# A change to a kernel

A Trainium2 kernel in raw Bass. Each change is traced through the code before it is run; then its result is given, and at the end why.

## The inputs

From the reference program:

~~~python
kernel_name = 'mk_decoder_preln_d2_seqx_r8_1dfb91'
~~~

The reference program's inputs, by name, type and shape:

~~~text
x: float32 [8, 128, 128]
ctx_1024: float32 [8, 128, 128]
mask_Bx1xSxS2_ik1: int32 [8, 1, 128, 128]
L0_attn_W_in: float32 [128, 128]
L0_attn_W_val: float32 [128, 128]
L0_attn_W_q: float32 [128, 128]
L0_attn_W_mix: float32 [4, 128]
L0_attn_W_rout: float32 [128, 128]
L0_attn_W_up: float32 [128, 128]
L0_attn_W_gate: float32 [128, 128]
L0_attn_W_down: float32 [128, 128]
L0_attn_logit_decay: float32 [4, 32]
L0_attn_initial_state: float32 [4, 32]
L0_xattn_Wq: float32 [128, 128]
L0_xattn_bq: float32 [128]
L0_xattn_Wk: float32 [128, 128]
L0_xattn_bk: float32 [128]
L0_xattn_Wv: float32 [128, 128]
L0_xattn_bv: float32 [128]
L0_xattn_Wo: float32 [128, 128]
L0_xattn_bo: float32 [128]
L0_ffn_router_w: float32 [16, 128]
L0_ffn_bias: float32 [16]
L0_ffn_gate_w: float32 [16, 128, 128]
L0_ffn_up_w: float32 [16, 128, 128]
L0_ffn_down_w: float32 [16, 128, 128]
L0_ffn_sh_gate_w: float32 [128, 256]
L0_ffn_sh_up_w: float32 [128, 256]
L0_ffn_sh_down_w: float32 [256, 128]
L1_attn_lt_w_in: float32 [384, 128]
L1_attn_lt_b_in: float32 [384]
L1_attn_lt_w_out: float32 [128, 128]
L1_attn_lt_b_out: float32 [128]
L1_attn_st_w_in: float32 [384, 128]
L1_attn_st_b_in: float32 [384]
L1_attn_st_w_out: float32 [128, 128]
L1_attn_st_b_out: float32 [128]
L1_attn_protos: float32 [8, 128]
L1_attn_fus_w: float32 [128, 256]
L1_attn_fus_b: float32 [128]
L1_ffn_centroids: float32 [8, 128]
L1_ffn_W1: float32 [8, 128, 512]
L1_ffn_b1: float32 [8, 512]
L1_ffn_W2: float32 [8, 512, 128]
L1_ffn_b2: float32 [8, 128]
~~~

## The kernel

This version passes the check below. Parts that the changes do not touch are left out, as marked.

~~~python
from contextlib import ExitStack
import concourse.bass as bass
from concourse import mybir
F32 = mybir.dt.float32
F16 = mybir.dt.float16
BF16 = mybir.dt.bfloat16
I32 = mybir.dt.int32
ALU = mybir.AluOpType
ACT = mybir.ActivationFunctionType
X = mybir.AxisListType.X
B, S, D = 8, 128, 128
H, HD = 16, 8
# ... lines 13 to 22 left out
E0, E0ALL = 16, 18
E1, FC1 = 8, 4
HALF = 4
DEPTH = 3
# ... lines 27 to 31 left out
        self.kind, self.i, self.n, self.norm = kind, i, n, norm
def one(ap):
    return ap.rearrange("p a n -> p (a n)")
def program(nc, A, out):
    ctx = ExitStack()
    with ctx:
# ... lines 38 to 45 left out
        xnT_all = sb("xnT_all", [128, B * S])
        xnT = sb("xnT", [128, 2 * S])
        stats = sb("stats", [128, B, 6])
# ... lines 49 to 70 left out
        r_w = sb("r_w", [128, E0 + E1])
# ... lines 72 to 137 left out
        xT_hi = sb("xT_hi", [128, B * S], F16)
        xT_lo = sb("xT_lo", [128, B * S], F16)
# ... lines 140 to 151 left out
        bk4, bk5, bk6, bk7 = (pb(f"bk{n}", 512) for n in (4, 5, 6, 7))
# ... lines 153 to 157 left out
        AV = bk6[:, 0:H * 17].rearrange("p (h c) -> p h c", c=17)
# ... lines 159 to 165 left out
        ln_stats, ln_step, xn_done, xnT_ps, xnT_sb, x_done, x_end = (
            sem(n) for n in ("ln_stats", "ln_step", "xn_done", "xnT_ps", "xnT_sb", "x_done", "x_end"))
# ... lines 168 to 174 left out
        u_st, u_exp, u_phi_0, u_phi_d1, u_phi_a1, u_plo_d, u_plo_p, u_vhi, u_vlo, u_av, u_rsum, u_norm, u_ao = (
# ... lines 176 to 181 left out
        r_ps, r_low, r_exp, r_step, gT_ps, gT_sb, b2_ps, b2_add = (
            sem(n) for n in ("r_ps", "r_low", "r_exp", "r_step", "gT_ps", "gT_sb", "b2_ps", "b2_add"))
        x_hi, x_lo = sem("x_hi"), sem("x_lo")
        c_whi, c_wlo, c_gu, c_silu, c_act, c_ghi, c_glo, c_y, c_acc = (
            sem("c_" + n) for n in ("whi", "wlo", "gu", "silu", "act", "ghi", "glo", "y", "acc"))
# ... lines 187 to 194 stand in the diff
        OUT_D = 6
        def cross(i):
            return Pair("cross", i, 2 * i, None)
        def long(j):
            first = isinstance(j, int) and j == 0
            return Pair("long", j, UNITS_D if first else UNITS_D - 2 + 6 * j, 0 if first else 2 * j - 1)
        def segment(j):
            first = isinstance(j, int) and j == 0
            return Pair("segment", j, UNITS_D + 2 if first else UNITS_D + 6 * j, None)
        def given(j):
            last = isinstance(j, int) and j == B // 2 - 1
            return Pair("given", j, UNITS_D + 22 if last else UNITS_D + 8 + 6 * j, 7 if last else 2 * j + 2)
        def stacks_of(p):
            return (q_seg, k_seg, SPLIT_ROWS + BITS) if p.kind == "segment" else (q_stack, k_stack, SPLIT_ROWS)
        def parts(p, s):
            if p.kind == "given":
                return xn[:, 2 + s, :], ctx_tok[:, s, :], ctx_tok[:, s, :]
            return qkv[:, s, 0:D], qkv[:, s, D:2 * D], qkv[:, s, 2 * D:]
        def attention_b(engine, stage):
            stage(cross(0), None, None)
            stage(cross(1), cross(0), None)
# ... lines 216 to 223 stand in the diff
            stage(long(1), segment(0), long(0))
            stage(segment(1), long(1), segment(0))
            with engine.Fori(1, B // 2 - 1) as j:
                stage(given(j - 1), segment(j), long(j), late=segment(j - 1))
                stage(long(j + 1), given(j - 1), segment(j))
                stage(segment(j + 1), long(j + 1), given(j - 1))
            last = B // 2 - 1
# ... lines 231 to 238 stand in the diff
            return one(x_all[:, bass.ds(b, 1), :]) if not isinstance(b, int) else x_all[:, b, :]
        block = ctx.enter_context(nc.Block())
        @block.sync
        def _(sp):
# ... lines 243 to 252 left out
            sp.dma_start(r_w[:, :], A["r_w"]).then_inc(ld_wb, 16)
            sp.dma_start(r_bias[:, :], A["r_bias"].partition_broadcast(128)).then_inc(ld_wb, 16)
            sp.dma_start(b2_sb[:, :], A["b2"]).then_inc(ld_wb, 16)
            def load_ctx_t(i):
                sp.dma_start(ctxT[:, :, :], A["ctx_t"][bass.ds(i, 1)].rearrange("a d b s -> (a d) b s")
                             if not isinstance(i, int) else A["ctx_t"][i]).then_inc(ld_ctx_t, 16)
# ... lines 259 to 278 left out
            with sp.Fori(1, B // 2) as i:
                sp.wait_ge(u_vlo, UNITS_D + 4 + 6 * i)
# ... lines 281 to 287 left out
            sp.wait_ge(f_acc, 2 * E1)
# ... lines 289 to 291 left out
        def _(pool):
            def rsqrt(group, count, at=0):
                v, y, t, w = (a[:, 0:count] for a in (ln_var, guess, newton, halley))
                taken = [0]
                def step(op):
                    taken[0] += 1
                    op.then_inc(ln_step, 1)
                    pool.wait_ge(ln_step, LN_STEPS * group + taken[0])
                pool.wait_ge(ln_stats, 2 * group + 2)
                pool.sem_inc(wait_held_p, 1)
                step(pool.tensor_scalar(v, mv[:, at:at + count, 1], EPS, None, ALU.add))
                pool.sem_inc(wait_held_p, 1)
                step(pool.tensor_scalar(y.bitcast(I32), v.bitcast(I32), -0.5, RSQRT_BITS, ALU.mult, ALU.add))
                step(pool.tensor_tensor(t, y, y, ALU.mult))
                step(pool.tensor_tensor(w, v, t, ALU.mult))
                pool.sem_inc(wait_held_p, 1)
                step(pool.tensor_scalar(t, w, 0.375, -1.25, ALU.mult, ALU.add))
                step(pool.tensor_tensor(t, t, w, ALU.mult))
                pool.sem_inc(wait_held_p, 1)
                step(pool.tensor_scalar(t, t, 1.875, None, ALU.add))
                step(pool.tensor_tensor(y, t, y, ALU.mult))
                step(pool.tensor_tensor(t, y, y, ALU.mult))
                step(pool.tensor_tensor(w, v, t, ALU.mult))
                pool.sem_inc(wait_held_p, 1)
                step(pool.tensor_scalar(t, w, -0.5, 1.5, ALU.mult, ALU.add))
                step(pool.tensor_tensor(rstd[:, at:at + count], y, t, ALU.mult))
                assert taken[0] == LN_STEPS
            pool.memset(ones_f[:, :], 1.0).then_inc(ready, 1)
            pool.memset(ones_h[:, :], 1.0)
            rsqrt(0, 4)
            rsqrt(1, 4, at=4)
# ... lines 323 to 326 left out
            pool.memset(ranked[:, :, E0:], SENTINEL)
            pool.memset(ranked1[:, :, E1:], SENTINEL)
            pool.memset(comb[:, 0:E0ALL - E0, :], 1.0)
            pool.memset(k_seg[:, :, :].rearrange("p s (h c) -> p s h c", c=SLOT)[:, :, :, 30:32], MAX_SCALE)
            pool.wait_ge(ready, 2)
# ... lines 332 to 338 stand in the diff
                    rsqrt(LN_D + r.norm, 2)
                if q:
                    for s in range(2):
                        pool.wait_ge((u_phi_d1, u_phi_a1)[s], q.n + 2)
                        pool.tensor_tensor(p_lo[:, s, 1, :], probs[:, s, 1, :], p_hi[:, s, 1, :], ALU.subtract)\
                            .then_inc(u_plo_p, 1)
                if r and r.kind == "given":
                    rsqrt(LN_D + r.norm, 2, at=2)
                    pool.wait_ge(e_any, 3 * r.i + 3)
                    pool.tensor_tensor(rstd_any[:, 2:4], rstd[:, 2:4], mask_any[:, :, 1], ALU.mult).then_inc(e_q, 1)
                if p:
                    for s in range(2):
                        _, _, v = parts(p, s)
                        pool.wait_ge(u_vhi, p.n + s + 1)
                        pool.tensor_tensor(v_split[:, s, :, HD:2 * HD], heads(v), v_split[:, s, :, 0:HD],
                                           ALU.subtract).then_inc(u_vlo, 1)
                if r:
                    q_all, k_all, _ = stacks_of(r)
                    for s in range(2):
                        qq, kk, _ = parts(r, s)
                        qs = q_all[:, s, :].rearrange("p (h c) -> p h c", c=SLOT)
                        ks = k_all[:, s, :].rearrange("p (h c) -> p h c", c=SLOT)
                        pool.wait_ge(u_hi, r.n + s + 1)
                        pool.tensor_tensor(qs[:, :, 16:24], heads(qq), qs[:, :, 0:8], ALU.subtract)
                        pool.tensor_tensor(ks[:, :, 8:16], heads(kk), ks[:, :, 0:8], ALU.subtract).then_inc(u_lo, 1)
            attention_b(pool, stage)
            def weights_low(e, slot):
                pool.wait_ge(c_whi, e + 1)
                pool.tensor_tensor(w0_lo[:, slot, :], w0[:, slot, :], w0_hi[:, slot, :], ALU.subtract).then_inc(c_wlo, 1)
            def gated_low(n, k):
# ... lines 369 to 376 stand in the diff
                if k == 4:
                    weights_low(DEPTH, 0)
                gated_low(k, k)
# ... lines 380 to 388 left out
            attention_de(pool, stage)
            def weights1_low(e, slot):
                pool.wait_ge(f_whi, e + 1)
                pool.tensor_tensor(w1_lo[:, slot, :], w1[:, slot, 0:1024], w1_hi[:, slot, :], ALU.subtract).then_inc(f_wlo, 1)
            def hidden_low(n, k):
                for fc in range(2):
                    pool.wait_ge(f_hi, 4 * n + fc + 1)
                    pool.tensor_tensor(hid_lo[:, k % 2, fc, :], hid[:, k % 2, fc, :], hid_hi[:, k % 2, fc, :],
# ... lines 397 to 404 stand in the diff
                    weights1_low(2, 0)
            with pool.Fori(1, E1 // 2 - 1) as p:
                for k in range(4):
# ... lines 408 to 410 left out
            for k in range(4):
                hidden_low(2 * E1 - 4 + k, k)
                if k == 0:
                    weights1_low(E1 - 1, 1)
        @block.scalar
        def _(act):
# ... lines 417 to 422 stand in the diff
            act.activation(mix_e[:, :, :], mix_e[:, :, :], ACT.Exp).then_inc(a_exp, 1)
            act.wait_ge(ld_wa, 32)
            act.activation(decay[:, :], decay_in[:, 0:1], ACT.Sigmoid)
# ... lines 426 to 428 left out
            for k, (dst, banks) in enumerate(((cand, (bank_c, bank_d)), (local_gate, (bk4[:, :], bk5[:, :])))):
# ... lines 430 to 440 left out
            def probs_high(n, s):
                act.wait_ge(u_exp, 2 * n + 1)
                act.activation(p_hi[:, s, 0, :], probs[:, s, 0, :], ACT.Copy).then_inc(u_phi_0, 1)
                if s == 1:
                    act.wait_ge(u_exp, 2 * n + 2)
                    act.activation(p_hi[:, s, 1, :], probs[:, s, 1, :], ACT.Copy).then_inc(u_phi_a1, 2)
            def inputs(r):
                for s in range(2):
                    if r.kind != "given" and not (isinstance(r.n, int) and r.n == 0):
                        act.wait_ge(u_vlo, r.n)
                    if r.kind == "cross":
                        act.wait_ge(v_ps, r.n + s + 1)
                        act.activation(qkv[:, s, 2 * D:], bk6[:, 384:512], ACT.Copy).then_inc(v_sb, 1)
                    elif r.kind != "given":
                        act.wait_ge(qk_ps, 8 + 4 * r.i + (2 if r.kind == "segment" else 0) + s + 1)
                        act.activation(qkv[:, s, :], bk5[:, 0:384], ACT.Copy).then_inc(qkv_sb, 1)
            def stacks(n, s):
                act.wait_ge(u_stack_ps, n + 1)
                act.activation(qkT[:, s, :, :].rearrange("p a b -> p (a b)"), bk7h, ACT.Copy).then_inc(u_qkT, 1)
            def stacks_m(n, s):
                act.wait_ge(u_qm_ps, n + 1)
                act.activation(qmT[:, s, :, :].rearrange("p a b -> p (a b)"), bk7h[:, 0:512], ACT.Copy)\
                   .then_inc(u_qmT, 1)
            def evac_ao(count, kind):
                act.wait_ge(aoT_ps, count + 1)
                act.activation(aoT[:, kind, :, :].rearrange("p s t -> p (s t)"), bk4[:, 256:512], ACT.Copy)\
                   .then_inc(aoT_sb, 1)
            def outputs(q):
                if q.kind == "cross":
                    evac_ao(q.i, 0)
                elif q.kind == "long":
# ... lines 472 to 478 stand in the diff
                    act.wait_ge(d_long_ps, late.i + 1)
                    act.activation(longT[:, :, :].rearrange("p s t -> p (s t)"), bk5[:, 0:256], ACT.Identity,
                                   bias=lt_bo[:, 0:1]).then_inc(d_long, 1)
                if p:
                    stacks(p.n, 0)
                if q:
                    probs_high(q.n, 0)
                    exps(q.n + 1, 1)
                if late:
                    act.wait_ge(d_shT_ps, late.i + 1)
                    act.activation(shortT[:, :, :].rearrange("p s t -> p (s t)"), bk5[:, 256:512], ACT.Copy)\
                       .then_inc(d_shT, 1)
                if p:
                    stacks(p.n + 1, 1)
                if q:
# ... lines 494 to 499 stand in the diff
                    inputs(r)
                if p:
                    stacks_m(p.n + 1, 1)
                if q:
                    outputs(q)
            attention_b(act, stage)
            def weights_high(e, count, slot):
                act.wait_ge(ld_w0[slot], 16 * count)
# ... lines 508 to 521 stand in the diff
            def silu(n, k):
                act.wait_ge(c_gu, n + 1)
                act.activation(silu_h[:, k % DEPTH, :], GATE[k % DEPTH], ACT.Silu).then_inc(c_silu, 1)
            def gated_high(n, k):
                act.wait_ge(c_act, n + 1)
                act.activation(gated_hi[:, k % DEPTH, :], gated[:, k % DEPTH, :], ACT.Copy).then_inc(c_ghi, 1)
# ... lines 528 to 543 left out
            attention_de(act, stage)
            def weights1_high(e, count, slot):
                act.wait_ge(ld_w1[slot], 16 * count)
                if not (isinstance(e, int) and e < 2):
                    act.wait_ge(f_y, 2 * e - 2)
# ... lines 549 to 555 stand in the diff
            def gelu(n, k):
                for fc in range(FC1):
                    act.wait_ge(f_h, 4 * n + fc + 1)
                    act.activation(hid[:, k % 2, fc, :], (bank_a, bank_b, bank_c, bank_d)[fc], ACT.Gelu,
                                   bias=w1[:, k // 2, 1024 + fc:1025 + fc]).then_inc(f_gelu, 1)
            for k in range(4):
                gelu(k, k)
                if k == 2:
                    weights1_high(2, 2, 0)
                    for h in range(2):
                        act.wait_ge(gT_ps, h + 1)
                        act.activation(gatesT[:, h * 512:(h + 1) * 512], (bk6, bk7)[h][0:E1, :], ACT.Copy)\
                           .then_inc(gT_sb, 1)
            with act.Fori(1, E1 // 2 - 1) as p:
# ... lines 570 to 573 left out
            for k in range(4):
                gelu(2 * E1 - 4 + k, k)
                if k == 0:
                    weights1_high(E1 - 1, E1 // 2, 1)
        @block.tensor
        def _(pe):
            def transposes(dst, first, count, at=0):
                for k in range(count):
                    pe.wait_ge(xn_done, first + k + 1)
                    mm = pe.transpose(dst[:, k * 128:(k + 1) * 128], xn[:, at + k, :], ident[:, :])
                mm.then_inc(xnT_ps, 1)
# ... lines 585 to 592 left out
            for b in range(B):
                if b % HALF == 0:
                    pe.wait_ge(xnT_sb, b // HALF + 1)
# ... lines 596 to 663 left out
            def scores(p, q, s):
# ... lines 665 to 667 left out
                for half in range(2):
# ... lines 669 to 672 left out
                    heads(s, half, rows, lambda r, g: qkT[r, s, g, :], lambda r, g: qkT[r, s, 4 + g, :],
                          p.kind == "given", False).then_inc(u_s, 1)
# ... lines 675 to 683 left out
            def scores_T(q, s):
                n = q.n + s
                pe.wait_ge(u_qmT, n + 1)
                for half in range(2):
                    if s == 1:
                        pe.wait_ge(u_exp, 2 * n - 1 + half)
                    heads(s, half, SLOT, lambda r, g: qkT[r, s, 4 + g, :], lambda r, g: qmT[r, s, g, :],
                          q.kind == "given", True).then_inc(u_st, 1)
            def values(n, s):
                pe.wait_ge(u_vlo, n + 1)
                if s == 1:
                    pe.wait_ge(u_norm, n)
# ... lines 696 to 715 left out
            def inputs(r, q):
                if r.kind == "cross":
                    pe.wait_ge(ld_ctx_t, 16 * r.i + 16)
                    pe.wait_ge(xnT_sb, XT_B + r.i + 1)
                    for s in range(2):
# ... lines 721 to 731 left out
                        elif q:
                            pe.wait_ge(u_norm, q.n + 2)
# ... lines 734 to 736 left out
                elif r.kind in ("long", "segment"):
                    at, bias, count = (0, B_LT, 4 * r.i) if r.kind == "long" else (3, B_ST, 4 * r.i + 2)
                    pe.wait_ge(xnT_sb, XT_D + r.i + 1)
                    for s in range(2):
                        if s == 1:
                            pe.wait_ge(qkv_sb, count + s)
# ... lines 743 to 745 left out
                    if r.kind == "segment":
                        if q:
                            pe.wait_ge(u_norm, q.n + 2)
# ... lines 749 to 758 left out
            def outputs(r, q, late):
                if q.kind == "given":
                    return
                if late:
                    pe.wait_ge(x_done, OUT_D + late.i + 1)
# ... lines 764 to 767 left out
                if q.kind == "cross":
# ... lines 769 to 771 left out
                    for s in range(2):
                        add_bias(bk5[:, 128 * s:128 * s + 128], B_O, 128)
                        mm = pe.matmul(bk5[:, 128 * s:128 * s + 128], aoT[:, 0, s, :], wb[:, 5 * D:], start=False,
                                       stop=True, skip_group_check=True)
                    mm.then_inc(o_ps, 1)
            def late_projections(late, p):
                pe.wait_ge(aoT_sb, AO_D + 2 * late.i + 2)
                if p:
                    pe.wait_ge(qkv_sb, 4 * p.i + 4)
                pe.matmul(bk5[:, 0:256], wd[:, 6 * D:7 * D], aoT[:, 0, :, :].rearrange("p s t -> p (s t)"),
                          start=True, stop=True).then_inc(d_long_ps, 1)
                for s in range(2):
                    dst = bk4[:, 128 * s:128 * s + 128]
# ... lines 785 to 788 left out
            def late_transposes(late):
                pe.wait_ge(d_short, late.i + 1)
                pe.wait_ge(d_long, late.i + 1)
                for s in range(2):
                    mm = pe.transpose(bk5[:, 256 + 128 * s:384 + 128 * s], short[:, s, :], ident[:, :])
                mm.then_inc(d_shT_ps, 1)
            def late_fusion(late):
                pe.wait_ge(d_shT, late.i + 1)
                for s in range(2):
                    dst = bk4[:, 128 * s:128 * s + 128]
                    add_bias(dst, B_FUS, 128)
                    pe.matmul(dst, longT[:, s, :], wd[:, 8 * D:9 * D], start=False, stop=False,
                              skip_group_check=True)
# ... lines 802 to 808 stand in the diff
                    segments(p)
                if late:
                    late_projections(late, p)
                if p:
                    stack_T(p, q, 0)
                if q:
                    scores_T(q, 1)
                if late:
                    late_transposes(late)
                if p:
                    if p.kind == "given":
                        pe.wait_ge(e_mask, p.i + 1)
                    stack_T(p, q, 1)
                    scores(p, q, 0)
                if late:
                    late_fusion(late)
                if q:
                    values(q.n, 0)
# ... lines 827 to 832 stand in the diff
                    values(q.n + 1, 1)
                if r:
                    inputs(r, q)
# ... lines 836 to 854 stand in the diff
                    pe.wait_ge(c_wlo, e + 1)
                t = slice(h * 512, (h + 1) * 512)
                for bank, c in ((GATE[k % DEPTH], slice(0, 128)), (UP[k % DEPTH], slice(128, 256))):
                    pe.matmul(bank, w0_hi[:, slot, c], xT_hi[:, t], start=True, stop=False)
                    pe.matmul(bank, w0_lo[:, slot, c], xT_hi[:, t], start=False, stop=False)
                    mm = pe.matmul(bank, w0_hi[:, slot, c], xT_lo[:, t], start=False, stop=True)
                mm.then_inc(c_gu, 1)
            def down(n, k, first):
# ... lines 863 to 865 left out
                if not first:
                    pe.wait_ge(c_acc, n - 1)
                for b in range(HALF):
                    t = slice(b * 128, (b + 1) * 128)
                    dst, g_hi, g_lo = (bk4, bk5)[h][:, t], gated_hi[:, k % DEPTH, t], gated_lo[:, k % DEPTH, t]
                    pe.matmul(dst, g_hi, w0_hi[:, slot, 256:384], start=True, stop=False)
# ... lines 872 to 879 stand in the diff
            for k in range(2 * DEPTH):
                down(k, k, k < 2)
                gate_up((k + 3) // 2, k + 3, (k + 3) % (2 * DEPTH))
            with pe.Fori(1, E0ALL // DEPTH - 1) as p:
                for k in range(2 * DEPTH):
                    down(2 * DEPTH * p + k, k, False)
                    gate_up(DEPTH * p + (k + 3) // 2, 2 * DEPTH * p + k + 3, (k + 3) % (2 * DEPTH))
            last = 2 * E0ALL - 2 * DEPTH
            for k in range(2 * DEPTH):
                down(last + k, k, False)
# ... lines 890 to 903 stand in the diff
                    pe.wait_ge(f_wlo, e + 1)
                t = slice(h * 512, (h + 1) * 512)
                for fc in range(FC1):
                    if not (isinstance(n, int) and n == 0):
                        pe.wait_ge(f_gelu, 4 * n - 3 + fc)
                    bank, c = (bank_a, bank_b, bank_c, bank_d)[fc], slice(fc * 128, (fc + 1) * 128)
                    pe.matmul(bank, w1_hi[:, slot, c], xT_hi[:, t], start=True, stop=False)
                    pe.matmul(bank, w1_lo[:, slot, c], xT_hi[:, t], start=False, stop=False)
                    pe.matmul(bank, w1_hi[:, slot, c], xT_lo[:, t], start=False, stop=True).then_inc(f_h, 1)
            def mixed(n, k, first):
# ... lines 914 to 917 left out
                if not first:
                    pe.wait_ge(f_acc, n - 1)
                for b in range(HALF):
                    t = slice(b * 128, (b + 1) * 128)
                    dst = (bk4, bk5)[h][:, t]
                    for fc in range(FC1):
                        c = slice(512 + fc * 128, 512 + (fc + 1) * 128)
                        pe.matmul(dst, hid_hi[:, h, fc, t], w1_hi[:, slot, c], start=fc == 0, stop=False)
# ... lines 926 to 933 stand in the diff
                if k == 1:
                    pe.wait_ge(r_step, 2)
                    for b in range(B):
                        mm = pe.transpose((bk6, bk7)[b // HALF][0:E1, b % HALF * 128:b % HALF * 128 + 128],
                                          gates1[:, b, :], ident[:, :])
                        if b % HALF == HALF - 1:
                            mm.then_inc(gT_ps, 1)
                    for h in range(2):
                        pe.wait_ge(gT_sb, h + 1)
                        for b in range(HALF):
                            t = h * 512 + b * 128
                            mm = pe.matmul((bk6, bk7)[h][:, b * 128:(b + 1) * 128], gatesT[:, t:t + 128], b2_sb[:, :],
                                           start=True, stop=True)
                        mm.then_inc(b2_ps, 1)
            with pe.Fori(1, E1 // 2 - 1) as p:
                for k in range(4):
                    hidden(2 * p + (k + 1) // 2, 4 * p + k + 1, (k + 1) % 4)
                    mixed(4 * p + k, k, False)
            last = 2 * E1 - 4
            for k in range(4):
                if k < 3:
                    hidden(E1 - 2 + (k + 1) // 2, last + k + 1, k + 1)
# ... lines 956 to 964 stand in the diff
                dve.sem_inc(wait_held, 1)
# ... lines 966 to 971 stand in the diff
                    dve.tensor_scalar(xn[:, at + k, :], seq(first + k), mv[:, at + k, 0:1],
                                      scale[:, at + k:at + k + 1], ALU.subtract, ALU.mult).then_inc(xn_done, 1)
            dve.wait_ge(ld_x, 16)
            norm_stats(0, 4, 0)
            norm_stats(4, 4, 1, at=4)
            norm_apply(0, 4, 0)
            norm_apply(4, 4, 1, at=4)
# ... lines 979 to 983 left out
            dve.tensor_tensor(bias_lo[:, :], bias_in[:, :], bias_hi[:, :], ALU.subtract).then_inc(made, 1)
            mix = bk6[:, 0:B * NS].rearrange("p (b n) -> p b n", b=B)
# ... lines 986 to 997 left out
            dve.tensor_tensor(mix_e[:, :, :], mix, mix_m[:, :].unsqueeze(2).to_broadcast([128, B, NS]), ALU.subtract)\
# ... lines 999 to 1012 left out
            for b in range(B):
                t = slice(b * S, (b + 1) * S)
                dve.wait_ge(a_upd, b // HALF + 1)
# ... lines 1016 to 1028 left out
            for h in range(2):
                t = slice(h * 512, (h + 1) * 512)
                dve.wait_ge(a_rs, h + 1)
                dve.tensor_tensor(states[:, t], (bk6, bk7)[h][:, :], wg[:, t], ALU.mult).then_inc(a_read, 1)
            for h in range(2):
                xs = x_all[:, HALF * h:HALF * (h + 1), :].rearrange("p b d -> p (b d)")
                dve.wait_ge(a_out, h + 1)
                dve.tensor_tensor(xs, (bk4, bk5)[h][:, :], xs, ALU.add).then_inc(x_done, 1)
            dve.wait_ge(x_done, 2)
# ... lines 1038 to 1046 left out
            def maxima(p, s):
                n, (q_all, _, top) = p.n + s, stacks_of(p)
                for half in range(2):
                    dve.wait_ge(u_s, 2 * n + half + 1)
                    dve.tensor_reduce(smax[:, s, 8 * half:8 * half + 8],
                                      sc[half][:, :].rearrange("p (h k) -> p h k", k=S), X, ALU.max).then_inc(u_max, 1)
# ... lines 1053 to 1057 left out
                dve.scalar_tensor_tensor(slots[:, :, :, top + 1], m, -1.0 / MAX_SCALE, slots[:, :, :, top],
                                         ALU.mult, ALU.subtract).then_inc(u_m, 1)
# ... lines 1060 to 1066 left out
            def normalise(n, s):
# ... lines 1068 to 1073 left out
                dve.tensor_tensor(av_l[:, s, :, :], AV[:, :, HD:2 * HD], wide, ALU.mult).then_inc(u_norm, 1)
                dve.wait_ge(u_norm, n + 1)
                dve.tensor_tensor(heads_of(ao[:, s, :]), av_h[:, s, :, :], av_l[:, s, :, :], ALU.add).then_inc(u_ao, 1)
            def rotate(p):
                for s in range(2):
# ... lines 1079 to 1081 left out
                    dve.tensor_tensor(rope_s[:, s, :], bk5[:, 256:512], rope[:, 256:512], ALU.mult).then_inc(rope_rd, 1)
                    dve.wait_ge(rope_rd, n + 1)
                    dve.tensor_tensor(qkv[:, s, 0:2 * D], rope_c[:, s, :], rope_s[:, s, :], ALU.add).then_inc(rope_m, 1)
            def inputs_segment(p):
                i = p.i
                logits = bk6[:, 384:400].rearrange("p (s e) -> p s e", s=2)
# ... lines 1088 to 1090 left out
                dve.tensor_reduce(seg_m[:, :, 0], logits, X, ALU.max).then_inc(d_lx, 1)
                dve.wait_ge(d_lx, 9 * i + 1)
                dve.tensor_tensor(seg_c[:, :, :], logits, each(seg_m[:, :, 0]), ALU.is_equal).then_inc(d_lx, 1)
# ... lines 1094 to 1145 left out
            def outputs(q):
                if q.kind == "cross":
                    dve.wait_ge(o_ps, q.i + 1)
                    dve.tensor_tensor(both(q.i), of_pair(bk5), both(q.i), ALU.add).then_inc(x_done, 1)
                elif q.kind == "given":
# ... lines 1151 to 1164 stand in the diff
                if late:
                    dve.wait_ge(d_short_ps, late.i + 1)
                    for s in range(2):
                        op = dve.scalar_tensor_tensor(short[:, s, :], bk4[:, 128 * s:128 * s + 128], lone[:, s, 1:2],
                                                      lone_x[:, s, :], ALU.mult, ALU.add)
                    op.then_inc(d_short, 1)
                if p and p.kind == "segment":
                    if late:
                        dve.wait_ge(d_short, late.i + 1)
# ... lines 1174 to 1179 stand in the diff
                    if p:
                        dve.wait_ge(d_lx, 9 * r.i)
                    norm_apply(2 * r.i, 2, LN_D + r.norm)
                if p:
                    maxima(p, 0)
                if late:
                    dve.wait_ge(o_ps, OUT_B + late.i + 1)
                    dve.tensor_tensor(both(late.i), of_pair(bk4), both(late.i), ALU.add).then_inc(x_done, 1)
                if r and r.kind == "given":
                    dve.wait_ge(x_done, OUT_D + r.i + 1)
                    norm_stats(2 * r.i, 2, LN_D + r.norm, at=2)
                if q:
                    probs_parts(q.n + 1, 1)
                if r and r.kind == "given":
# ... lines 1194 to 1200 left out
                if p:
                    for s in range(2):
                        _, _, v = parts(p, s)
# ... lines 1204 to 1209 stand in the diff
                    inputs_segment(r)
                if q:
                    outputs(q)
                if r and r.kind == "given":
                    dve.wait_ge(e_q, r.i + 1)
                    norm_apply(2 * r.i, 2, LN_D + r.norm, at=2, scale=rstd_any)
                    dve.wait_ge(ld_ctx, 16 * r.i + 16)
                if r:
                    for s in range(2):
                        if r.kind == "cross":
                            dve.wait_ge(rope_m, r.n + s + 1)
                        elif r.kind == "given":
# ... lines 1222 to 1224 left out
                        if not (isinstance(r.n, int) and r.n == 0):
# ... lines 1226 to 1228 left out
                        segment_rows(r)
            dve.wait_ge(ready, 3)
            dve.wait_ge(made, 4)
# ... lines 1232 to 1247 stand in the diff
            def link(op):
                chain[0] += 1
                op.then_inc(chained, 1)
                dve.wait_ge(chained, CHAIN0 + chain[0])
            def top(k, values, rest, width):
# ... lines 1253 to 1259 left out
                link(dve.tensor_scalar(picked[:, :, 0:width], rest[:, :, 0:width], TAKEN, None, ALU.is_equal))
# ... lines 1261 to 1264 left out
            def add_experts(y, done, weights, e, n, k, first):
                dve.wait_ge(y, n + 1)
                if not first:
                    dve.wait_ge(done, n - 1)
                for b in range(HALF):
                    bb = HALF * (k % 2) + b
                    w = weights[:, e, bb:bb + 1] if isinstance(e, int) else one(weights[:, bass.ds(e, 1), bb:bb + 1])
                    op = dve.scalar_tensor_tensor(x_all[:, bb, :], (bk4, bk5)[k % 2][:, b * 128:(b + 1) * 128], w,
# ... lines 1273 to 1299 left out
            def route_ranked():
# ... lines 1301 to 1306 left out
                for b in range(B):
                    sel = g_sel[:, b, :].unsqueeze(2).to_broadcast([128, 4, 4])
                    r4 = ranked[:, b, 0:E0].rearrange("p (g c) -> p g c", c=4)
                    op = dve.tensor_tensor(r4, r4, sel, ALU.add)
                link(op)
            def route_weights():
                top(4, ranked, left, E0)
# ... lines 1314 to 1318 left out
                link(dve.tensor_tensor(comb[:, E0ALL - E0:, :].rearrange("p e b -> p b e"), sg[:, :, :],
                                       wsum[:, :].unsqueeze(2).to_broadcast([128, B, E0]), ALU.mult))
            dve.wait_ge(r_ps, 1)
            dve.tensor_scalar(sg[:, :, :], bk6[:, 0:B * E0].rearrange("p (b e) -> p b e", b=B), -88.0, None, ALU.max)\
# ... lines 1323 to 1325 left out
            for k, route in enumerate((route_scores, route_groups, route_ranked, route_weights)):
                route()
                add_experts(c_y, c_acc, comb, k // 2, k, k, k < 2)
                gate(k + 3, k + 3)
            for k in range(4, 6):
                add_experts(c_y, c_acc, comb, k // 2, k, k, False)
                gate(k + 3, k + 3)
            with dve.Fori(1, E0ALL // DEPTH - 1) as p:
                for k in range(2 * DEPTH):
                    add_experts(c_y, c_acc, comb, DEPTH * p + k // 2, 2 * DEPTH * p + k, k, False)
# ... lines 1336 to 1352 stand in the diff
            def split_hidden(n, k):
                for fc in range(FC1):
                    dve.wait_ge(f_gelu, 4 * n + fc + 1)
                    dve.tensor_copy(hid_hi[:, k % 2, fc, :], hid[:, k % 2, fc, :]).then_inc(f_hi, 1)
                dve.wait_ge(f_hi, 4 * n + 4)
                dve.tensor_tensor(hid_lo[:, k % 2, 2:4, :], hid[:, k % 2, 2:4, :], hid_hi[:, k % 2, 2:4, :],
                                  ALU.subtract).then_inc(f_lo_d, 1)
# ... lines 1360 to 1362 left out
            s1 = sg[:, :, 0:E1]
            link(dve.tensor_scalar(s1, s1, 1.0, None, ALU.add))
            link(dve.reciprocal(ranked1[:, :, 0:E1], s1))
            top(2, ranked1, left1, E1)
            link(dve.tensor_tensor(s1, ranked1[:, :, 0:E1], picked[:, :, 0:E1], ALU.mult))
            link(dve.tensor_reduce(wsum[:, :], s1, X, ALU.add))
            link(dve.reciprocal(wsum[:, :], wsum[:, :]))
            wide = wsum[:, :].unsqueeze(2).to_broadcast([128, B, E1])
            dve.tensor_tensor(gates1[:, :, :], s1, wide, ALU.mult).then_inc(r_step, 2)
            dve.tensor_tensor(comb1[:, :, :].rearrange("p e b -> p b e"), s1, wide, ALU.mult)
            for h in range(2):
                xs = x_all[:, HALF * h:HALF * (h + 1), :].rearrange("p b d -> p (b d)")
                dve.wait_ge(b2_ps, h + 1)
                op = dve.tensor_tensor(xs, (bk6, bk7)[h][:, :], xs, ALU.add)
# ... lines 1377 to 1380 left out
            with dve.Fori(1, E1 // 2) as p:
# ... lines 1382 to 1443 left out
~~~

## The check

Each version is built for the chip and then run in the instruction-level simulator with its race detector on. The run must end, and the outputs must be finite and agree with the reference within bounds. A version can fail by a data race, a semaphore race, a deadlock, NaN or inf, wrong values, a read of memory that it has not written, or a refusal by the build. The simulator fills memory that was never written with NaN and refuses most reads of bytes that still belong to an earlier tile.

## Change 1, to the kernel above

~~~diff
--- before.py
+++ after.py
@@ -187,8 +187,12 @@
         f_whi, f_wlo, f_h, f_gelu, f_hi, f_lo_p, f_lo_d, f_y, f_acc = (
             sem("f_" + n) for n in ("whi", "wlo", "h", "gelu", "hi", "lo_p", "lo_d", "y", "acc"))
         XN_B, XN_C, XN_D, XN_F = 8, 16, 24, 40
+        X_HI = {}
         XT_B, XT_C, XT_D, XT_F = 2, 6, 8, 12
         LN_B, LN_C, LN_D, LN_F = 2, 6, 8, 16
+        X_HI[LN_C], X_HI[LN_F] = 0, 2
+        XN_OF = {LN_C: XN_C, LN_F: XN_F}
+        XT_OF = {LN_C: XT_C, LN_F: XT_F}
         UNITS_D = 8
         AO_D = 4
         OUT_B = 4
@@ -216,8 +220,8 @@
             with engine.Fori(1, B // 2 - 1) as i:
                 stage(cross(i + 1), cross(i), cross(i - 1))
             last = B // 2 - 1
-            stage(None, cross(last), cross(last - 1))
-            stage(None, None, cross(last))
+            stage(None, cross(last), cross(last - 1), ahead=LN_C)
+            stage(None, None, cross(last), last=True)
         def attention_de(engine, stage):
             stage(long(0), None, None)
             stage(segment(0), long(0), None)
@@ -231,8 +235,8 @@
             stage(given(last - 1), segment(last), long(last), late=segment(last - 1))
             stage(None, given(last - 1), segment(last))
             stage(given(last), None, given(last - 1), late=segment(last))
-            stage(None, given(last), None)
-            stage(None, None, given(last))
+            stage(None, given(last), None, ahead=LN_F)
+            stage(None, None, given(last), last=True)
         B_QK, B_V, B_O = 0, 512, 640
         B_LT, B_ST, B_STO, B_FUS = 768, 1152, 1536, 1664
         def seq(b):
@@ -332,7 +336,9 @@
             pool.memset(k_stack[:, :, :].rearrange("p s (h c) -> p s h c", c=SLOT)[:, :, :, 24:26], MAX_SCALE)\
                 .then_inc(ready, 1)
             heads = lambda a: a.rearrange("p (h c) -> p h c", c=HD)
-            def stage(r, p, q, late=None):
+            def stage(r, p, q, late=None, ahead=None, last=False):
+                if ahead:
+                    rsqrt(ahead, 4, at=4)
                 if r and r.kind == "cross":
                     rsqrt(LN_B + r.i, 2)
                 if r and r.kind == "long":
@@ -369,8 +375,7 @@
                 pool.wait_ge(c_ghi, n + 1)
                 pool.tensor_tensor(gated_lo[:, k % DEPTH, :], gated[:, k % DEPTH, :], gated_hi[:, k % DEPTH, :],
                                    ALU.subtract).then_inc(c_glo, 1)
-            rsqrt(LN_C, 4)
-            rsqrt(LN_C + 1, 4, at=4)
+            rsqrt(LN_C + 1, 4)
             for e in range(DEPTH):
                 weights_low(e, e)
             for k in range(2 * DEPTH):
@@ -397,8 +402,7 @@
                                        ALU.subtract).then_inc(f_lo_p, 1)
             weights1_low(0, 0)
             weights1_low(1, 1)
-            rsqrt(LN_F, 4)
-            rsqrt(LN_F + 1, 4, at=4)
+            rsqrt(LN_F + 1, 4)
             for k in range(4):
                 hidden_low(k, k)
                 if k == 2:
@@ -417,6 +421,10 @@
             def evac_xT(dst, src, count):
                 act.wait_ge(xnT_ps, count)
                 act.activation(dst, src, ACT.Copy).then_inc(xnT_sb, 1)
+            def evac_parts(ffn, h):
+                t, bank = slice(h * 512, (h + 1) * 512), (bk4, bk5)[h][:, :]
+                evac_xT(xnT_all[:, t], bank, XT_OF[ffn] + h + 1)
+                act.activation(xT_hi[:, t], bank, ACT.Copy).then_inc(x_hi, 1)
             evac_xT(xnT_all[:, 0:512], bk4[:, :], 1)
             evac_xT(xnT_all[:, 512:1024], bk5[:, :], 2)
             act.wait_ge(a_sub, 1)
@@ -472,7 +480,7 @@
                     evac_ao(AO_D + 2 * q.i, 0)
                 elif q.kind == "segment":
                     evac_ao(AO_D + 2 * q.i + 1, 1)
-            def stage(r, p, q, late=None):
+            def stage(r, p, q, late=None, ahead=None, last=False):
                 if q:
                     exps(q.n, 0)
                 if late:
@@ -494,6 +502,8 @@
                     probs_high(q.n + 1, 1)
                 if p:
                     stacks_m(p.n, 0)
+                if ahead:
+                    evac_parts(ahead, 0)
                 if r and r.kind in ("cross", "long"):
                     evac_xT(xnT[:, :], bk4[:, 0:256], (XT_B if r.kind == "cross" else XT_D) + r.i + 1)
                 if r:
@@ -508,14 +518,9 @@
                 if not (isinstance(e, int) and e < DEPTH):
                     act.wait_ge(c_y, 2 * e - 4)
                 act.activation(w0_hi[:, slot, :], w0[:, slot, :], ACT.Copy).then_inc(c_whi, 1)
-            def evac_parts(count):
-                for h in range(2):
-                    t = slice(h * 512, (h + 1) * 512)
-                    evac_xT(xnT_all[:, t], (bk4, bk5)[h][:, :], count + h + 1)
-                    act.activation(xT_hi[:, t], (bk4, bk5)[h][:, :], ACT.Copy).then_inc(x_hi, 1)
             for e in range(DEPTH):
                 weights_high(e, 1, e)
-            evac_parts(XT_C)
+            evac_parts(LN_C, 1)
             act.wait_ge(r_low, 1)
             act.activation(sg[:, :, :], sg[:, :, :], ACT.Exp, scale=-1.0)\
                .then_inc(r_exp, 1)
@@ -549,7 +554,7 @@
                 act.activation(w1_hi[:, slot, :], w1[:, slot, 0:1024], ACT.Copy).then_inc(f_whi, 1)
             weights1_high(0, 1, 0)
             weights1_high(1, 1, 1)
-            evac_parts(XT_F)
+            evac_parts(LN_F, 1)
             act.wait_ge(r_low, 2)
             act.activation(sg[:, :, 0:E1], sg[:, :, 0:E1], ACT.Exp, scale=-1.0)\
                .then_inc(r_exp, 1)
@@ -802,7 +807,7 @@
                     mm = pe.matmul(dst, shortT[:, s, :], wd[:, 9 * D:10 * D], start=False, stop=True,
                                    skip_group_check=True)
                 mm.then_inc(o_ps, 1)
-            def stage(r, p, q, late=None):
+            def stage(r, p, q, late=None, ahead=None, last=False):
                 if q:
                     scores_T(q, 0)
                 if p and p.kind == "segment":
@@ -827,6 +832,8 @@
                 if p:
                     scores(p, q, 1)
                     stack_maxima(p, 0)
+                if ahead:
+                    transposes(bk4[:, :], XN_OF[ahead], 4, at=4)
                 if r:
                     normed(r)
                 if q:
@@ -836,19 +843,20 @@
                 if p:
                     stack_maxima(p, 1)
                 if q:
+                    if ahead:
+                        pe.wait_ge(x_hi, X_HI[ahead] + 1)
                     outputs(r, q, late)
             pe.wait_ge(ready, 3)
             pe.wait_ge(made, 4)
             pe.wait_ge(ld_wb, 7 * 16)
             attention_b(pe, stage)
-            transposes(bk4[:, :], XN_C, 4)
-            transposes(bk5[:, :], XN_C + 4, 4, at=4)
-            for b in range(B):
-                if b % HALF == 0:
-                    pe.wait_ge(xnT_sb, XT_C + b // HALF + 1)
-                mm = pe.matmul(bk6[:, E0 * b:E0 * (b + 1)], xnT_all[:, b * S:(b + 1) * S], r_w[:, 0:E0],
-                               start=True, stop=True)
-            mm.then_inc(r_ps, 1)
+            def logits(ffn, h, weights, width):
+                pe.wait_ge(xnT_sb, XT_OF[ffn] + h + 1)
+                for b in range(HALF * h, HALF * (h + 1)):
+                    mm = pe.matmul(bk6[:, width * b:width * (b + 1)], xnT_all[:, b * S:(b + 1) * S], weights,
+                                   start=True, stop=True)
+                if h == 1:
+                    mm.then_inc(r_ps, 1)
             def gate_up(e, n, k):
                 slot, h = k // 2 % DEPTH, k % 2
                 if h == 0:
@@ -872,8 +880,12 @@
                     pe.matmul(dst, g_hi, w0_lo[:, slot, 256:384], start=False, stop=False)
                     mm = pe.matmul(dst, g_lo, w0_hi[:, slot, 256:384], start=False, stop=True)
                 mm.then_inc(c_y, 1)
+            logits(LN_C, 0, r_w[:, 0:E0], E0)
+            pe.wait_ge(x_lo, 1)
+            gate_up(0, 0, 0)
+            transposes(bk5[:, :], XN_C + 4, 4)
+            logits(LN_C, 1, r_w[:, 0:E0], E0)
             pe.wait_ge(x_lo, 2)
-            gate_up(0, 0, 0)
             gate_up(0, 1, 1)
             pe.wait_ge(r_low, 1)
             gate_up(1, 2, 2)
@@ -890,14 +902,6 @@
                 if k < DEPTH:
                     gate_up((last + k + 3) // 2, last + k + 3, k + 3)
             attention_de(pe, stage)
-            transposes(bk4[:, :], XN_F, 4)
-            transposes(bk5[:, :], XN_F + 4, 4, at=4)
-            for b in range(B):
-                if b % HALF == 0:
-                    pe.wait_ge(xnT_sb, XT_F + b // HALF + 1)
-                mm = pe.matmul(bk6[:, E1 * b:E1 * (b + 1)], xnT_all[:, b * S:(b + 1) * S], r_w[:, E0:],
-                               start=True, stop=True)
-            mm.then_inc(r_ps, 1)
             def hidden(e, n, k):
                 slot, h = k // 2, k % 2
                 if h == 0:
@@ -926,8 +930,12 @@
                         pe.matmul(dst, hid_hi[:, h, fc, t], w1_lo[:, slot, c], start=False, stop=False)
                         mm = pe.matmul(dst, hid_lo[:, h, fc, t], w1_hi[:, slot, c], start=False, stop=fc == FC1 - 1)
                 mm.then_inc(f_y, 1)
+            logits(LN_F, 0, r_w[:, E0:], E1)
+            pe.wait_ge(x_lo, 3)
+            hidden(0, 0, 0)
+            transposes(bk5[:, :], XN_F + 4, 4)
+            logits(LN_F, 1, r_w[:, E0:], E1)
             pe.wait_ge(x_lo, 4)
-            hidden(0, 0, 0)
             for k in range(4):
                 hidden((k + 1) // 2, k + 1, (k + 1) % 4)
                 mixed(k, k, k < 2)
@@ -956,9 +964,9 @@
                 mixed(last + k, k, False)
         @block.vector
         def _(dve):
-            def norm_stats(first, count, group, at=0):
+            def norm_stats(first, count, group, at=0, early=0):
                 dve.sem_inc(wait_held, 1)
-                for k in range(count):
+                for k in range(early, count):
                     op = dve.bn_stats(stats[:, at + k, :], seq(first + k))
                 op.then_inc(ln_stats, 1)
                 dve.wait_ge(ln_stats, 2 * group + 1)
@@ -966,6 +974,10 @@
                 for k in range(count):
                     op = dve.bn_aggr(mv[:, at + k, :], stats[:, at + k, :])
                 op.then_inc(ln_stats, 1)
+            def early_stats(first, count):
+                dve.sem_inc(wait_held, 1)
+                for k in range(count):
+                    dve.bn_stats(stats[:, k, :], seq(first + k))
             def norm_apply(first, count, group, at=0, scale=rstd):
                 dve.wait_ge(ln_step, LN_STEPS * group + LN_STEPS)
                 for k in range(count):
@@ -1151,14 +1163,28 @@
                     for s in range(2):
                         dve.wait_ge(u_ao, q.n + s + 1)
                         dve.tensor_tensor(seq(2 * q.i + s), ao[:, s, :], seq(2 * q.i + s), ALU.add).then_inc(x_end, 1)
+            def low_part(ffn, h):
+                t = slice(h * 512, (h + 1) * 512)
+                dve.wait_ge(x_hi, X_HI[ffn] + h + 1)
+                dve.tensor_tensor(xT_lo[:, t], xnT_all[:, t], xT_hi[:, t], ALU.subtract).then_inc(x_lo, 1)
             def both(i):
                 return x_all[:, bass.ds(2 * i, 2), :] if not isinstance(i, int) else x_all[:, 2 * i:2 * i + 2, :]
             def of_pair(bank):
                 return bank[:, 0:256].rearrange("p (s d) -> p s d", s=2)
-            def stage(r, p, q, late=None):
+            def stage(r, p, q, late=None, ahead=None, last=False):
+                if ahead == LN_C:
+                    dve.wait_ge(x_done, 4)
+                if ahead:
+                    norm_stats(0, 4, ahead, at=4)
+                if last:
+                    if q.kind == "cross":
+                        dve.wait_ge(x_done, 5)
+                    else:
+                        dve.wait_ge(x_end, 6)
+                    early_stats(4, 2)
                 if r and r.kind == "cross":
                     norm_stats(r.n, 2, LN_B + r.i)
-                if r and r.kind == "long":
+                if r and r.kind == "long" and not (isinstance(r.i, int) and r.i == 0):
                     norm_stats(2 * r.i, 2, LN_D + r.norm)
                 if p and p.kind == "segment":
                     counts(p)
@@ -1174,6 +1200,8 @@
                     alone(p)
                 if q:
                     probs_parts(q.n, 0)
+                if ahead:
+                    norm_apply(0, 4, ahead, at=4)
                 if r and r.kind == "cross":
                     norm_apply(r.n, 2, LN_B + r.i)
                 if r and r.kind == "long":
@@ -1204,6 +1232,8 @@
                         if p.kind == "cross":
                             dve.wait_ge(v_sb, p.n + s + 1)
                         dve.tensor_copy(v_split[:, s, :, 0:HD], heads_of(v)).then_inc(u_vhi, 1)
+                if ahead:
+                    low_part(ahead, 0)
                 if r and r.kind == "cross":
                     rotate(r)
                 if r and r.kind == "segment":
@@ -1232,16 +1262,9 @@
             dve.wait_ge(ld_wb, 7 * 16)
             attention_b(dve, stage)
             dve.wait_ge(x_done, 2 + B // 2)
-            def low_parts(count):
-                for h in range(2):
-                    t = slice(h * 512, (h + 1) * 512)
-                    dve.wait_ge(x_hi, count + h + 1)
-                    dve.tensor_tensor(xT_lo[:, t], xnT_all[:, t], xT_hi[:, t], ALU.subtract).then_inc(x_lo, 1)
-            norm_stats(0, 4, LN_C)
-            norm_stats(4, 4, LN_C + 1, at=4)
-            norm_apply(0, 4, LN_C)
-            norm_apply(4, 4, LN_C + 1, at=4)
-            low_parts(0)
+            norm_stats(4, 4, LN_C + 1, early=2)
+            norm_apply(4, 4, LN_C + 1)
+            low_part(LN_C, 1)
             chain = [0]
             chained = rope_m
             CHAIN0 = 8
@@ -1336,17 +1359,18 @@
                     gate(2 * DEPTH * p + k + 3, k + 3)
             last = 2 * E0ALL - 2 * DEPTH
             for k in range(2 * DEPTH):
+                if k == 2 * DEPTH - 1:
+                    dve.wait_ge(c_acc, last + k)
+                    norm_stats(0, 2, LN_D)
                 add_experts(c_y, c_acc, comb, (last + k) // 2, last + k, k, False)
                 if k < DEPTH:
                     gate(last + k + 3, k + 3)
             dve.wait_ge(c_acc, 2 * E0ALL)
             attention_de(dve, stage)
             dve.wait_ge(x_end, B)
-            norm_stats(0, 4, LN_F)
-            norm_stats(4, 4, LN_F + 1, at=4)
-            norm_apply(0, 4, LN_F)
-            norm_apply(4, 4, LN_F + 1, at=4)
-            low_parts(2)
+            norm_stats(4, 4, LN_F + 1, early=2)
+            norm_apply(4, 4, LN_F + 1)
+            low_part(LN_F, 1)
             dve.wait_ge(r_ps, 2)
             dve.tensor_scalar(sg[:, :, 0:E1], bk6[:, 0:B * E1].rearrange("p (b e) -> p b e", b=B), -88.0, None, ALU.max)\
                .then_inc(r_low, 1)
~~~

### Trace

1. Hunks in order.
 - Constants: adds `X_HI`, `XN_OF`, `XT_OF`.
 - Schedules: the last two stages of each attention gain `ahead=LN_C/LN_F` and `last=True`.
 - Pool: `rsqrt(ahead, 4, at=4)` opens the ahead stage; only `rsqrt(LN_C + 1, 4)` and `rsqrt(LN_F + 1, 4)` remain afterwards.
 - ACT: `evac_parts(ffn, h)` per half; half 0 (bk4 to `xnT_all`, `xT_hi`) moves into the ahead stage.
 - PE: half-0 transposes into bk4 in the ahead stage, a wait on `x_hi` before `outputs`, `logits` per half into bk6, first `gate_up`/`hidden` before the second half.
 - DVE: `early` statistics, `early_stats`, `low_part` per half, first `norm_stats(0, 2, LN_D)` moved into the last expert trips.

2. Does the group count of `ln_stats` stay in order? Cross groups are 2 to 5. `cross(3)` is normalised in the trip i=2, before the ahead stage takes group 6, which waits for 13 and 14. Group 7 follows (15, 16). `norm_stats(0, 2, LN_D)` is group 8 and waits 17, after group 7. Given(3) is group 15, taken one stage before group 16. Pool takes the same sequence, so `ln_step` agrees.

3. Are the rows of x final when read? `x_done` is 2 before attention B; cross(0) and cross(1) raise it to 4 by trip i=2, and `dve.wait_ge(x_done, 4)` covers rows 0 to 3. The last stage waits 5, which cross(2) gives in the ahead stage, then reads rows 4 and 5. In the second attention given(0) and given(1) finish in the loop, and given(2) in `stage(given(last), None, given(last - 1), ...)`, so `x_end` is 6 for rows 4 and 5. For rows 0 to 3 there is no direct wait, but later DVE work, such as the `u_norm` update that `dve.wait_ge(u_norm, n + 1)` waits for, lies behind those writes in the queue the Trainium skill calls strict FIFO.

4. Moved LN_D statistics: at k = 5 the wait is `c_acc >= last + 5`, so trip k=4, which writes half 0, has finished. Rows 0 and 1 are in half 0 and trip 5 touches rows 4 to 7. Closed.

5. Slots. The ahead half uses `stats`, `mv`, `rstd` and `xn` 4 to 7; given uses 2 and 3, long uses 0 and 1. `early_stats` fills `stats` 0 and 1, and `early=2` fills 2 and 3 with rows 6 and 7. All four are written before `bn_aggr`, and the wait on the last one's increment separates them.

6. Transpose counts. `xn_done`: 8 + 8 = 16 before LN_C; the two halves give 20 and 24 = `XN_D`. The second attention adds 16, reaching 40 = `XN_F`. `xnT_ps` goes 6, 7, 8 and then 12, 13, 14. `x_hi` goes 1, 2, 3, 4 and `x_lo` follows. The waits 1, 2, 3, 4 on PE match.

7. Is bk4 free in the ahead stage of attention B? The transposes cover columns 0 to 511, and `aoT` uses 256 to 511. The matmul in the prior `outputs` consumes `aoT`, ACT's evacuation having come first. The new `aoT` write is behind `pe.wait_ge(x_hi, X_HI[ahead] + 1)`, after ACT's two reads of bk4. In the second attention the ahead stage has q None, so no `outputs` follows there, and `mixed` first writes bk4 behind `x_lo >= 4`. Closed.

8. Could the new order after attention B deadlock? PE `gate_up(0, 0, 0)` needs `c_whi` and `c_wlo`. ACT runs `weights_high` before `evac_parts(LN_C, 1)`. Pool needs only DVE's group 7 statistics before `weights_low`. DVE reaches those without the half-1 transposes. No cycle.

9. The removed block carried a dependency. Formerly the first logits waited `xnT_sb` for a half normalised after `dve.wait_ge(x_end, B)`, hence after all of DVE's attention reads. Now `logits(ffn, 0, ...)` waits `XT_OF[ffn] + 1`, which ACT gives in the ahead stage, before the last stage. What else keeps bk6 free? `AV = bk6[:, 0:H * 17]` is columns 0 to 271.

10. Case LN_C: 16-wide logits for four batches write bk6 columns 0 to 63. The last stage has q = cross(3). PE's `outputs` for cross transposes `ao` and uses `aoT`, whose producer `u_ao` comes after the AV reads in `normalise`. The aoT and `o_ps` work thus places PE behind the AV reads. The waits themselves are in the left-out lines 764 to 771, but this data dependency is that of the unchanged code. Closed.

11. Case LN_F: the last stage has q = given(3), and PE's `outputs` begins `if q.kind == "given": return`. No wait comes from it. By numbers: given(3) has n = 8 + 22 = 30, units 30 and 31. PE runs `values(31, 1)`, which waits `u_vlo >= 32` and `u_norm >= 31`; that second wait proves only that unit 30's AV was read. PE then writes unit 31 into AV. With r, p and late None, nothing follows in the stage.

12. Next on PE: `logits(LN_F, 0, r_w[:, E0:], E1)`. Its wait is `xnT_sb >= 13`, met one stage earlier by ACT's `evac_parts(ahead, 0)`. It writes bk6 columns 0 to 31 with `start=True`. Unit 31's AV is read by DVE in `normalise`, for example `dve.tensor_tensor(av_l[:, s, :, :], AV[:, :, HD:2 * HD], wide, ALU.mult).then_inc(u_norm, 1)`, which raises `u_norm` to 32. No printed PE wait asks for 32 before the logits. `x_lo >= 3` comes after half-0 logits, and low_part half 0 also ran in the ahead stage. `f_wlo` comes in `hidden`, later still.

13. Could an indirect order close it? `r_w` and `xnT_all` half 0 are ready early. `u_vlo` is a Pool event before the values. The DVE read itself must follow unit 31's matmul, so no event prior to that matmul can order the read before the logits. Only a PE wait placed after `values(31, 1)` could, and the only one printed is the already met `xnT_sb`. The tail of `values` is left out; it is unchanged and no printed line suggests a wait there. The logits columns overlap heads 0 and 1 of AV, and the Trainium skill makes a TensorE write beside a VectorE read in one bank and quadrant a collision even at other columns.

14. Remaining half-1 work: `transposes(bk5, XN_F + 4, 4)` waits `xn_done >= 45`, behind DVE's `x_end >= 8`, so it is ordered. The second half of logits is likewise ordered.

15. Forecast: the counts hold and no deadlock appears. The fault is the first logits of the second feed-forward, a PE write to bk6 with nothing ordering it against DVE's last AV read. Wrong values could follow, but the race detector would meet the unordered pair first.

Verdict before the run: it fails with a data race (chance of passing: 8 in 100).

### Result

The version failed with a data race.

~~~text
PsumBankConflict: PSUM bank conflict (core 0): DVE READ(bk6) and the earlier PE WRITE(bk6) both use PSUM bank 6, partitions 0-31, and nothing orders them: the earlier instruction is PE instruction #3414 and engine DVE is only synchronized with PE instructions through #3410.
Prior Instruction I-5123 :  PE Matmult out=[dt.float32@bk6_set+24:[[512, 128], [1, 8]]] in=[dt.float32@r_w_set+16:[[24, 128], [1, 8]], dt.float32@xnT_all_set+384:[[1024, 128], [1, 128]]] start_tensor_calc=True stop_tensor_calc=True tile_size=(128, 128) tile_position=(0, 0) 
Current Instruction I-7740 : DVE Reciprocal wait:S[u_av]>=32 out=[dt.float32@rsum_set+16:[[32, 128], [1, 16]]] in=[dt.float32@bk6_set+16:[[512, 128], [17, 16]]]  update:S[u_rsum]++1
~~~

## Trying a fix

Steps 11 and 12 found this fault: PE #3414 is the first `logits(LN_F, 0, ...)` matmul, `bk6` columns 24 to 31, and the unordered DVE `Reciprocal`, waiting `u_av >= 32`, reads unit 31's AV. PE needs `u_norm >= UNITS_D + 24`, 32, after `values(31, 1)`.

~~~diff
--- before.py
+++ after.py
@@ -931,4 +931,5 @@
                         mm = pe.matmul(dst, hid_lo[:, h, fc, t], w1_hi[:, slot, c], start=False, stop=fc == FC1 - 1)
                 mm.then_inc(f_y, 1)
+            pe.wait_ge(u_norm, UNITS_D + 24)
             logits(LN_F, 0, r_w[:, E0:], E1)
             pe.wait_ge(x_lo, 3)
~~~

The increment to 32 sits on DVE's last read of AV for unit 31, so the logits now follow every such read. It is the final `u_norm` count: 8 cross units and 24 others. DVE reaches it from the already issued `values(31, 1)`, needing nothing later from PE, so no cycle appears. The remaining risk is a hidden fault later, in the early `hidden(0, 0, 0)` or the split half-1 work; the printed counts there hold. Chance of passing: 87 in 100.

The patched version passed the check.

PE #3414, which writes columns 24 to 31 from `xnT_all` at 384, is the fourth matmul of `logits(LN_F, 0, ...)`, that of b = 3, and not the first. The pass confirms that `u_norm` >= 32 orders the LN_F logits behind unit 31's AV reads and that the wait ends; it is no proof for a chip, where the patched version was not run. The patch cures the fault and keeps the early half-0 work. It gives up only the overlap of the first logits, and of PE work queued behind them, with those reads. No other printed place is shown to need mending.

## Why change 1 failed

The deciding rule is on the Trainium skill's PSUM page: a TensorE write and a VectorE read of one bank and quadrant must not overlap, even at other columns. Before the change `dve.wait_ge(x_end, B)` protected the bank, since the logits waited for a half normalised behind it. On a chip such an overlap raises PSUM_COLLISION and mostly gives the reader wrong data, and the third logits matmul (columns 16 to 23) overwrites AV's column 16, which the `Reciprocal` reads. A chip run is at risk; not run.

The trace in hindsight. Steps 9 and 11 to 13 decided it, and they hold: the removed `x_end` dependency, `xnT_sb` >= 13 already met, `u_norm` >= 31 inside `values` covering only unit 30, and no printed PE wait for 32. The result settles the doubt about the left-out tail of `values`: nothing there orders the logits behind unit 31's reads. The trace quoted the `av_l` line as an example; the message names the Reciprocal, an earlier read in the same group. Step 10 rested on left-out lines for the cross `outputs`; the message does not name that site, and the patched version passed with it unchanged.

To carry over. When matmuls into a reused PSUM bank move ahead of a removed dependency, check that a PE wait issued after the last matmul of the old contents covers the other engine's last read; a wait already met one stage earlier proves nothing.
